# Decoder layer with linear attention, cross-attention, shared and routed top-4 experts

A Trainium2 kernel in raw Bass, and a series of changes to it. Each change is traced through the code, then its result is given.

The kernel runs 2048 tokens through attention, normalization and routing in four groups of 512, each engine looping over the groups on its own queue. SP loads inputs and weights. PE multiplies fp16 high and low parts into PSUM; ACT and DVE evacuate it, and with Pool they normalize and route. Pool scatters each token row into `xs` by expert, and a second loop takes tiles of 128 rows through the expert weights in two alternating slots `p`, adding results into `acc[p]`. A last loop sums the two accumulators and normalizes. Explicit semaphores order everything, waited on through `need`, `apart` and plain `wait_ge`.

## The inputs

The reference program's inputs, by name, type and shape:

~~~text
x: float32 [32, 64, 256]
ctx_512: float32 [32, 64, 64]
L0_attn_Wq: float32 [256, 256]
L0_attn_bq: float32 [256]
L0_attn_Wk: float32 [256, 256]
L0_attn_bk: float32 [256]
L0_attn_Wv: float32 [256, 256]
L0_attn_bv: float32 [256]
L0_attn_Wo: float32 [256, 256]
L0_attn_bo: float32 [256]
L0_xattn_Wc: float32 [256, 256]
L0_xattn_bc: float32 [256]
L0_ffn_router_w: float32 [16, 256]
L0_ffn_w_gate: float32 [16, 256, 176]
L0_ffn_w_up: float32 [16, 256, 176]
L0_ffn_w_down: float32 [16, 176, 256]
L0_ffn_sh_gate: float32 [256, 704]
L0_ffn_sh_up: float32 [256, 704]
L0_ffn_sh_down: float32 [704, 256]
L0_ffn_sh_gate_w: float32 [256, 1]
~~~

## The kernel

This version passes the check below. Parts that the changes do not touch are left out, as marked.

~~~python
from contextlib import ExitStack
import concourse.bass as bass
from concourse import mybir
F32, F16 = mybir.dt.float32, mybir.dt.float16
U32, I32 = mybir.dt.uint32, mybir.dt.int32
ALU = mybir.AluOpType
ACT = mybir.ActivationFunctionType
AX = mybir.AxisListType.X
P = 128
B, S, D = 32, 64, 256
N = B * S
KC = D // P
HD = 16
NG, HPG = 4, 4
C = NG * HD
VW = 2 * (HD + 1)
E, TOPK = 16, 4
IM, IS = 176, 704
IC = -(-IS // P)
W_SCALE = 64.0
W_BACK = 1.0 / W_SCALE
ATTN_EPS, LN_EPS, TOP_MIN = 1e-6, 1e-5, 1e-9
GROUPS = 4
GT = N // GROUPS
TQ = GT // P
GB = GT // S
EPG = E // GROUPS
ROW = D + E + 1
REGION = N + P
DUMP = E * REGION
NO_TOKEN = 1 << 20
W_PARTS = dict(q=KC * D, kv=KC * 2 * D, o=KC * D, c=KC * D, r=KC * (E + 1), gu=KC * 2 * IS, dn=IC * D)
# ... lines 33 to 36 left out
W_COLS = _n
W_PIECES = [(0, W_AT["o"]), (W_AT["o"], W_AT["gu"]), (W_AT["gu"], W_COLS)]
EG = KC * 2 * IM
EW = EG + KC * D
CF_PARTS = dict(ident=P, head_mask=P, decay_row=S, decay_col=1, slot=1, token=TQ, eps=1, iota=E,
                region=E, steps=E, upto=E * E, evens=P // 2)
CF_AT, _n = {}, 0
for _name, _cols in CF_PARTS.items():
    CF_AT[_name] = _n
    _n += _cols
CF_COLS = _n
RSQRT_STEPS = 3
RSQRT = 2 + 2 * RSQRT_STEPS
R_CHAIN = 31
PER = dict(
    ld_xT=16, ld_x=16, ld_ctx=16, ctx_in=16 * 2 * NG, ld_v=16 * NG, ld_exp=16 * EPG, st_acc=16,
    scattered=16 * TQ * TOPK,
    xT_hi=1, xT_lo=1, ctx_hi=1, ctx_lo=1, v_hi=1, v_lo=1, x_bo=1,
    q_proj=KC, q_relu=KC, q_decay=KC, kv_proj=TQ, kv_read=2 * TQ, k_relu=TQ,
    kv_state=GB, kv_masked=2 * GB, attn_nd=GB, attn_den=TQ, attn_rec=TQ, attn_div=TQ, attn_hi=TQ, attn_lo=TQ,
    wo_done=TQ, ln1_sum=TQ, ln1_stat=TQ, ln1_mv=TQ, ln1_rstd=TQ * RSQRT, x1_norm=TQ, x1_bc=TQ,
    x1T=TQ, x1T_hi=TQ, x1T_lo=TQ, s_done=GB, s_max=GB, m_T=GB, m_copied=GB, st_done=GB,
    exp_done=GB, e_hi=GB, e_lo=GB, pv_done=GB, pv_rec=GB, pv_norm=GB, aT=TQ, aT_hi=TQ, aT_lo=TQ,
    wc_done=TQ, ln2_sum=TQ, ln2_stat=TQ, ln2_mv=TQ, ln2_rstd=TQ * RSQRT, x2_norm=TQ,
    row_hi=TQ, row_lo=TQ, x2T=TQ, x2T_read=TQ, router=1, r_chain=R_CHAIN, r_exp=2, rank=1,
    g_done=IC, u_done=IC, silu=IC, h_mul=IC, h_hi=IC, h_lo=IC, down=TQ, acc_row=TQ,
    w_hi=EPG, w_lo=EPG,
)
SLOT_SEMS = ("xg_in", "xg_T", "xg_read", "meta", "e_gu", "e_silu", "e_mul", "e_hT", "e_hhi", "e_hlo",
             "e_y", "e_yw", "e_id", "e_add")
LAST_SEMS = ("f_in", "f_sum", "f_stat", "f_mv", "f_rstd", "f_out", "f_st")
ONCE_SEMS = ("ld_const", "ld_w0", "ld_w1", "ld_w2", "ld_ind", "setup", "ws_hi", "ws_lo", "st_zero", "t_chain", "t_rows",
             "t_tab", "st_pad", "waits_apart")
SETUP = 9
THREE = ((0, 0), (1, 0), (0, 1))
def chunk_rows(c):
    return min(P, IS - c * P)
def decoder_layer_program(nc, t, out):
    xs = nc.dram_tensor("xs_rows", [DUMP + P, ROW], F32, kind="Internal").ap()
    acc = [nc.dram_tensor(f"acc{p}", [N, D], F32, kind="Internal").ap() for p in range(2)]
    with ExitStack() as ctx:
        def sb(name, shape, dt=F32):
            return ctx.enter_context(nc.sbuf_tensor(name, shape, dt))
        def over(buffer, shape, dt=F32, at=0):
            cols = 1
            for n in shape[1:]:
                cols *= n
            cols = cols if dt != F16 else cols // 2
            view = buffer[0:shape[0], at:at + cols]
            if dt != F32:
                view = view.bitcast(dt)
            names = "abcde"[:len(shape) - 1]
            return view.rearrange(f"p ({' '.join(names)}) -> p {' '.join(names)}", **dict(zip(names, shape[1:])))
        w_stage = sb("w_stage", [P, W_COLS])
        w16 = sb("w16", [P, 2, W_COLS], F16)
        e_stage = sb("e_stage", [P, EW])
        e_w16 = sb("e_w16", [P, E, 2, EW], F16)
        cf = sb("cf", [P, CF_COLS])
        ch = sb("ch", [P, 3 * P], F16)
        bq_col = sb("bq_col", [P, KC])
        bias_rows = sb("bias_rows", [P, 4, D])
        bk_row, bv_row, bo_row, bc_row = (bias_rows[:, n, :] for n in range(4))
        def const(name):
            return cf[:, CF_AT[name]:CF_AT[name] + CF_PARTS[name]]
        ident, head_mask, decay_row = const("ident"), const("head_mask"), const("decay_row")
        id16, tri16, ones16 = ch[:, 0:P], ch[:, P:2 * P], ch[:, 2 * P:3 * P]
        def weight(name, part, chunk, lo, n):
            width = {"q": D, "kv": 2 * D, "o": D, "c": D, "r": E + 1, "gu": 2 * IS, "dn": D}[name]
            a = W_AT[name] + chunk * width + lo
            return w16[:, part, a:a + n]
# ... lines 107 to 185 left out
        TAB_ROW, TAB_PAD, TAB_LAPS = P, 2 * P, 2 * P + E
        tab = sb("tab", [1, TAB_LAPS + 1], I32)
        xg = over(xT[:, :, :].rearrange("p k n -> p (k n)"), [P, 2, ROW])
        xg16 = xg[:, :, 0:D].bitcast(F16)
        xgT = over(xT_then_x1T, [P, 2, 2 * KC, P], F16)
        ehT = over(xT_then_x1T, [P, 2, 2, KC, P], F16, at=2 * D)
        eh = over(queries_then_x2T, [P, 2, KC * P])
        ye = over(queries_then_x2T, [P, 2, D], at=2 * D)
        e_gate = over(w_stage, [P, 2, IM])
        meta = sb("meta", [P, 2, E + 1])
        ids = sb("ids", [P, 2], U32)
        fa = over(x1[:, :, :].rearrange("p q d -> p (q d)"), [P, 2, 2, D])
        fo = over(x_in[:, :, :].rearrange("p q d -> p (q d)"), [P, 2, D])
        fsum = over(x_in[:, :, :].rearrange("p q d -> p (q d)"), [P, 2, D], at=2 * D)
        fstat = sb("fstat", [P, 2, 6])
        fmv = sb("fmv", [P, 2, 2])
        frstd = sb("frstd", [P, 2])
        fhalf = sb("fhalf", [P, 2])
        bank = [ctx.enter_context(nc.psum_tensor(f"bank{k}", [P, 512], F32)) for k in range(8)]
        bP, bK, bN, bW, bT, bE = bank[0:2], bank[2:4], bank[4], bank[5], bank[6], bank[7]
        def half(b):
            return b[:, :].bitcast(F16)
        sems = {k: ctx.enter_context(nc.semaphore("s_" + k)) for k in (*PER, *ONCE_SEMS)}
        slot_sem = {k: [ctx.enter_context(nc.semaphore(f"s_{k}{p}")) for p in range(2)]
                    for k in (*SLOT_SEMS, *LAST_SEMS)}
        def need(eng, name, i, n=None):
            eng.wait_ge(sems[name], i * PER[name] + (PER[name] if n is None else n))
        def apart(eng, sem, value):
            eng.wait_ge(sem, value)
            eng.sem_inc(sems["waits_apart"], 1)
        def bc(ap, shape):
            return ap.broadcast_to(list(shape))
        block = ctx.enter_context(nc.Block())
        @block.sync
        def _(sp):
            def load_group(i, later):
                if later:
                    need(sp, "xT_hi", i, 0)
                    need(sp, "xT_lo", i, 0)
                sp.dma_start(xT[:, :, :], t["xT"][:, :, bass.ts(i, GT)].rearrange("k p n -> p k n")
                             ).then_inc(sems["ld_xT"], 16)
                if later:
                    apart(sp, sems["ctx_hi"], i * PER["ctx_hi"])
                    apart(sp, sems["ctx_lo"], i * PER["ctx_lo"])
                sp.dma_start(c_stage[:, :, :], t["ctxT"][:, bass.ts(i, GB), :]).then_inc(sems["ld_ctx"], 16)
                if later:
                    need(sp, "v_hi", i, 0)
                    need(sp, "v_lo", i, 0)
                for g in range(NG):
                    r, w = (g % 2) * S, (g % 2) * (HD + 1)
                    sp.dma_start(v_stage[r:r + S, :, g // 2, w:w + HD],
                                 t["ctx"][bass.ts(i, GB), :, g * HD:(g + 1) * HD].rearrange("b t d -> t b d")
                                 ).then_inc(sems["ld_v"], 16)
                if later:
                    need(sp, "ln2_sum", i, 0)
                sp.dma_start(x_in[:, :, :], t["x"][bass.ts(i, GT), :].rearrange("(q p) d -> p q d", p=P)
                             ).then_inc(sems["ld_x"], 16)
            def place_context(i):
                need(sp, "ctx_hi", i)
                need(sp, "ctx_lo", i)
                need(sp, "st_done", i, 0)
                for part in range(2):
                    for g in range(NG):
                        sp.dma_start(c16[g * HD:(g + 1) * HD, part, :, g * S:(g + 1) * S],
                                     c_parts[g * HD:(g + 1) * HD, part, :, :]).then_inc(sems["ctx_in"], 16)
            def load_experts(i):
                for n in range(EPG):
                    need(sp, "w_hi", i, n)
                    need(sp, "w_lo", i, n)
                    sp.dma_start(e_stage[:, :], t["e_w"][bass.ds(i * EPG + n, 1)].rearrange("a p c -> p (a c)")
                                 ).then_inc(sems["ld_exp"], 16)
            def store_group(i):
                need(sp, "acc_row", i)
                sp.dma_start(acc[0][bass.ts(i, GT), :].rearrange("(q p) d -> p q d", p=P), x2[:, :, :]
                             ).then_inc(sems["st_acc"], 16)
            sp.dma_start(cf[:, :], t["cf"]).then_inc(sems["ld_const"], 16)
            sp.dma_start(ch[:, :], t["ch"]).then_inc(sems["ld_const"], 16)
            sp.dma_start(bq_col[:, :], t["bq"]).then_inc(sems["ld_const"], 16)
            sp.dma_start(bias_rows[:, :, :].rearrange("p n d -> p (n d)"), t["biases"].partition_broadcast(P)
                         ).then_inc(sems["ld_const"], 16)
            def load_weights(n):
                a, b = W_PIECES[n]
                sp.dma_start(w_stage[:, a:b], t["w"][:, a:b]).then_inc(sems[f"ld_w{n}"], 16)
            load_weights(0)
            sp.wait_ge(sems["setup"], SETUP)
            load_group(0, False)
            for n in range(1, len(W_PIECES)):
                load_weights(n)
            sp.dma_start(c16[C:C + NG, 0, :, :], t["pick"]).then_inc(sems["ld_ind"], 16)
            sp.dma_start(acc[1].rearrange("(n p) d -> p n d", p=P),
                         bc(zeros[:, :].unsqueeze(1), [P, N // P, D])).then_inc(sems["st_zero"], 16)
            with sp.Fori(0, GROUPS - 1) as i:
                place_context(i)
                load_experts(i)
                load_group(i + 1, True)
                store_group(i)
            place_context(GROUPS - 1)
            load_experts(GROUPS - 1)
            store_group(GROUPS - 1)
            sp.wait_ge(sems["t_tab"], 1)
            sp.dma_start(xs[DUMP:DUMP + P, :], pad_row[:, :]).then_inc(sems["st_pad"], 16)
            for e in range(E):
                after = sp.value_load(tab[0:1, TAB_PAD + e:TAB_PAD + e + 1], min_val=0, max_val=DUMP - P)
                sp.dma_start(xs[bass.ds(after, P), :], pad_row[:, :]).then_inc(sems["st_pad"], 16)
            sp.wait_ge(sems["st_pad"], 16 * (E + 1))
            need(sp, "scattered", GROUPS - 1)
            laps = sp.value_load(tab[0:1, TAB_LAPS:TAB_LAPS + 1], min_val=0, max_val=P // 2 - 1)
            with sp.Fori(0, laps + 1) as j:
                for p in range(2):
                    first = sp.value_load(tab[0:1, bass.ds(TAB_ROW + 2 * j + p, 1)], min_val=0, max_val=DUMP)
                    sp.wait_ge(slot_sem["xg_T"][p], j)
                    sp.wait_ge(slot_sem["meta"][p], j)
                    sp.dma_start(xg[:, p, :], xs[bass.ds(first, P), :]).then_inc(slot_sem["xg_in"][p], 16)
            for p in range(2):
                apart(sp, slot_sem["e_add"][p], laps * 16 + 16)
            with sp.Fori(0, N // P // 2) as j:
                for p in range(2):
                    sp.wait_ge(slot_sem["f_sum"][p], j)
                    for a in range(2):
                        sp.dma_start(fa[:, p, a, :], acc[a][bass.ds(j * 2 * P + p * P, P), :]
                                     ).then_inc(slot_sem["f_in"][p], 16)
            for p in range(2):
                sp.wait_ge(slot_sem["f_st"][p], 16 * (N // P // 2))
        @block.tensor
        def _(pe):
            def three(out, lhs, rhs, chunks):
                steps = [(w, d, k) for k in range(chunks) for w, d in THREE]
                for n, (w, d, k) in enumerate(steps):
                    last = pe.matmul(out, lhs(w, d, k), rhs(w, d, k), start=n == 0, stop=n == len(steps) - 1)
                return last
            def q_projection(i):
                need(pe, "xT_hi", i)
                need(pe, "xT_lo", i)
                for c in range(KC):
                    if c == 0:
                        need(pe, "r_chain", i, 0)
                    else:
                        need(pe, "h_mul", i, 0)
                    three(bP[c][:, :], lambda w, d, k: weight("q", w, k, c * P, P),
                          lambda w, d, k: xT16[:, d, k, :], KC).then_inc(sems["q_proj"], 1)
            def kv_projection(i, q):
                if q < 2:
                    need(pe, "q_relu", i, q + 1)
                else:
                    need(pe, "kv_read", i, 2 * (q - 1))
                three(bP[q % 2][:, :], lambda w, d, k: xT16[:, d, k, q * P:(q + 1) * P],
                      lambda w, d, k: weight("kv", w, k, 0, 2 * D), KC).then_inc(sems["kv_proj"], 1)
            def kv_state(i, b):
                q, r = b // 2, (b % 2) * S
                need(pe, "k_relu", i, q + 1)
                need(pe, "kv_read", i, 2 * (q + 1))
                if b < 2:
                    need(pe, "h_mul", i, 0)
                else:
                    need(pe, "kv_masked", i, 2 * (b - 1))
                for c in range(KC):
                    last = pe.matmul(bK[b % 2][:, c * (P + 1):(c + 1) * (P + 1)], kb[r:r + S, q, c * P:(c + 1) * P],
                                     vb[r:r + S, q, c, :], start=True, stop=True)
                last.then_inc(sems["kv_state"], 1)
            def attention(i, b):
                need(pe, "kv_masked", i, 2 * (b + 1))
                if b == 0:
                    need(pe, "q_decay", i)
                    need(pe, "h_mul", i, 0)
                if b % 2 == 0 and b:
                    need(pe, "attn_div", i, b // 2)
                for m, state in enumerate((kv_m, k_sum)):
                    for c in range(KC):
                        a = m * D + c * P + (b % 2) * S
                        last = pe.matmul(bN[:, a:a + S], state[:, b % 2, c, :], qd[:, c, b * S:(b + 1) * S],
                                         start=True, stop=True)
                last.then_inc(sems["attn_nd"], 1)
            def attention_out(i, q):
                need(pe, "attn_hi", i, q + 1)
                need(pe, "attn_lo", i, q + 1)
                if q == 0:
                    need(pe, "acc_row", i, 0)
                else:
                    need(pe, "ln1_sum", i, q)
                three(bW[:, 0:D], lambda w, d, k: a16[:, q % 2, d, k, :],
                      lambda w, d, k: weight("o", w, k, 0, D), KC).then_inc(sems["wo_done"], 1)
            def x1_transposes(i, q):
                if q == 0:
                    need(pe, "acc_row", i, 0)
                else:
                    need(pe, "x1T_lo", i, q)
                apart(pe, sems["x1_norm"], i * PER["x1_norm"] + q + 1)
                for h in range(HPG):
                    last = pe.transpose(bT[0:C, h * P:(h + 1) * P], x1[:, q, h * C:(h + 1) * C], ident)
                last.then_inc(sems["x1T"], 1)
            def scores(i, b):
                q = b // 2
                need(pe, "x1T_hi", i, q + 1)
                if b == 0:
                    need(pe, "ctx_in", i)
                if b < 2:
                    need(pe, "kv_masked", i)
                else:
                    need(pe, "s_max", i, b - 1)
                for hp in range(2):
                    last = pe.matmul(bK[b % 2][:, hp * NG * S:(hp + 1) * NG * S],
                                     xh[0:C, 0, q, b % 2, hp * P:(hp + 1) * P], c16[0:C, 0, b, :],
                                     start=True, stop=True)
                last.then_inc(sems["s_done"], 1)
            def max_transposes(i, b):
                need(pe, "s_max", i, b + 1)
                if b == 0:
                    need(pe, "kv_read", i)
                else:
                    need(pe, "m_copied", i, b)
                for hp in range(2):
                    last = pe.transpose(half(bP[0])[0:NG, hp * P:(hp + 1) * P], m16[:, b % 2, hp * NG:(hp + 1) * NG], id16)
                last.then_inc(sems["m_T"], 1)
            def scores_T(i, b):
                q = b // 2
# ... lines 401 to 458 left out
            def router(i):
                need(pe, "m_copied", i)
                need(pe, "x2T_read", i)
                for q in range(TQ):
                    last = three(bP[0][:, q * (E + 1):(q + 1) * (E + 1)],
                                 lambda w, d, k: x2T16[:, d, k, q * P:(q + 1) * P],
                                 lambda w, d, k: weight("r", w, k, 0, E + 1), KC)
                last.then_inc(sems["router"], 1)
# ... lines 467 to 486 left out
            def shared_down(i, q):
# ... lines 488 to 499 left out
                last.then_inc(sems["down"], 1)
            pe.wait_ge(sems["ld_const"], 64)
            pe.wait_ge(sems["ws_hi"], len(W_PIECES))
            pe.wait_ge(sems["ws_lo"], len(W_PIECES))
# ... lines 504 to 545 left out
            def slot_transposes(j, p):
                pe.wait_ge(slot_sem["xg_in"][p], 16 * (j + 1))
                pe.wait_ge(slot_sem["xg_read"][p], j)
                for a in range(2 * KC):
                    last = pe.transpose(half((bT, bE)[p])[:, a * P:(a + 1) * P], xg16[:, p, a * P:(a + 1) * P], id16)
                last.then_inc(slot_sem["xg_T"][p], 1)
            def slot_up(j, p):
                e = pe.value_load(tab[0:1, bass.ds(2 * j + p, 1)], min_val=0, max_val=E - 1)
                pe.wait_ge(slot_sem["xg_read"][p], j + 1)
                pe.wait_ge(slot_sem["e_mul"][p], j)
                three(bP[p][:, 0:2 * IM], lambda w, d, k: xgT[:, p, d * KC + k, :],
                      lambda w, d, k: e_w16[:, bass.ds(e, 1), w, k * 2 * IM:(k + 1) * 2 * IM].rearrange("p a n -> p (a n)"),
                      KC).then_inc(slot_sem["e_gu"][p], 1)
            def slot_h_transposes(j, p):
                pe.wait_ge(slot_sem["e_mul"][p], j + 1)
                pe.wait_ge(slot_sem["e_hlo"][p], j)
                for k in range(KC):
                    last = pe.transpose(bK[p][:, k * P:(k + 1) * P], eh[:, p, k * P:(k + 1) * P], ident)
                last.then_inc(slot_sem["e_hT"][p], 1)
            def slot_down(j, p):
                e = pe.value_load(tab[0:1, bass.ds(2 * j + p, 1)], min_val=0, max_val=E - 1)
                pe.wait_ge(slot_sem["e_hhi"][p], j + 1)
                pe.wait_ge(slot_sem["e_hlo"][p], j + 1)
                pe.wait_ge(slot_sem["e_yw"][p], j)
                three((bN, bW)[p][:, 0:D], lambda w, d, k: ehT[:, p, d, k, :],
                      lambda w, d, k: e_w16[:, bass.ds(e, 1), w, EG + k * D:EG + (k + 1) * D].rearrange("p a n -> p (a n)"),
                      KC).then_inc(slot_sem["e_y"][p], 1)
            pe.wait_ge(sems["t_tab"], 1)
            need(pe, "acc_row", GROUPS - 1)
            need(pe, "w_hi", GROUPS - 1)
            need(pe, "w_lo", GROUPS - 1)
            laps = pe.value_load(tab[0:1, TAB_LAPS:TAB_LAPS + 1], min_val=0, max_val=P // 2 - 1)
            slot_transposes(0, 0)
            slot_up(0, 0)
            slot_transposes(0, 1)
            slot_up(0, 1)
            slot_h_transposes(0, 0)
            with pe.Fori(0, laps) as j:
                slot_transposes(j + 1, 0)
                slot_down(j, 0)
# ... lines 586 to 590 left out
                slot_h_transposes(j + 1, 0)
            slot_down(laps, 0)
            slot_h_transposes(laps, 1)
            slot_down(laps, 1)
        @block.scalar
        def _(act):
            def split_expert(i, n):
                act.wait_ge(sems["ld_exp"], i * PER["ld_exp"] + 16 * (n + 1))
                act.activation(e_w16[:, bass.ds(i * EPG + n, 1), 0, :].rearrange("p a c -> p (a c)"),
                               e_stage[:, :], ACT.Copy, scale=W_SCALE).then_inc(sems["w_hi"], 1)
            act.wait_ge(sems["ld_const"], 64)
            for n, (a, b) in enumerate(W_PIECES):
                act.wait_ge(sems[f"ld_w{n}"], 16)
                act.activation(w16[:, 0, a:b], w_stage[:, a:b], ACT.Copy, scale=W_SCALE).then_inc(sems["ws_hi"], 1)
            with act.Fori(0, GROUPS) as i:
# ... lines 606 to 615 left out
                need(act, "ctx_in", i, 0)
                act.activation(c_parts[:, 0, :, :], c_stage[:, :, :], ACT.Copy).then_inc(sems["ctx_hi"], 1)
                need(act, "ld_v", i)
                need(act, "pv_done", i, 0)
# ... lines 620 to 638 left out
                def x1T_hi(q):
                    need(act, "x1T", i, q + 1)
                    if q == 0:
                        need(act, "st_done", i, 0)
                    act.activation(xh[0:C, 0, q, :, :].rearrange("p b (h s) -> p h b s", h=HPG),
                                   bT[0:C, :].rearrange("p (h b s) -> p h b s", h=HPG, b=2), ACT.Copy
                                   ).then_inc(sems["x1T_hi"], 1)
# ... lines 646 to 696 left out
            def slot_silu(j, p):
                act.wait_ge(slot_sem["e_gu"][p], j + 1)
                act.wait_ge(slot_sem["e_mul"][p], j)
                act.activation(e_gate[:, p, :], bP[p][:, 0:IM], ACT.Silu, scale=W_BACK).then_inc(slot_sem["e_silu"][p], 1)
            def slot_h_hi(j, p):
                act.wait_ge(slot_sem["e_hT"][p], j + 1)
                act.wait_ge(slot_sem["e_y"][p], j)
                act.activation(ehT[:, p, 0, :, :], bK[p][:, 0:KC * P].rearrange("p (k n) -> p k n", k=KC), ACT.Copy
                               ).then_inc(slot_sem["e_hhi"][p], 1)
            def slot_weighted(j, p):
                e = act.value_load(tab[0:1, bass.ds(2 * j + p, 1)], min_val=0, max_val=E - 1)
                act.wait_ge(slot_sem["e_y"][p], j + 1)
                act.wait_ge(slot_sem["meta"][p], j + 1)
                act.wait_ge(slot_sem["e_add"][p], 16 * j)
                act.activation(ye[:, p, :], (bN, bW)[p][:, 0:D], ACT.Copy, scale=meta[:, p, bass.ds(e, 1)]
                               ).then_inc(slot_sem["e_yw"][p], 1)
            act.wait_ge(sems["t_tab"], 1)
            laps = act.value_load(tab[0:1, TAB_LAPS:TAB_LAPS + 1], min_val=0, max_val=P // 2 - 1)
            slot_silu(0, 0)
            slot_silu(0, 1)
            slot_h_hi(0, 0)
            with act.Fori(0, laps) as j:
                slot_weighted(j, 0)
                slot_silu(j + 1, 0)
# ... lines 721 to 723 left out
                slot_h_hi(j + 1, 0)
            slot_weighted(laps, 0)
            slot_h_hi(laps, 1)
            slot_weighted(laps, 1)
            with act.Fori(0, N // P // 2) as j:
                for p in range(2):
# ... lines 730 to 732 left out
        def _(dve):
            dve.memset(vb[:, :, :, P:P + 1], 1.0).then_inc(sems["setup"], 1)
            dve.memset(mask16[:, TQ, :], 0.0).then_inc(sems["setup"], 1)
            dve.wait_ge(sems["ld_const"], 64)
            dve.tensor_copy(token[:, :], const("token")).then_inc(sems["setup"], 1)
            dve.tensor_copy(count[:, :], const("region")).then_inc(sems["setup"], 1)
# ... lines 739 to 743 left out
            def split_expert(i, n):
                need(dve, "w_hi", i, n + 1)
                w = e_w16[:, bass.ds(i * EPG + n, 1), :, :].rearrange("p a s c -> p (a s) c")
                dve.scalar_tensor_tensor(w[:, 1, :], e_stage[:, :], W_SCALE, w[:, 0, :], ALU.mult,
                                         ALU.subtract).then_inc(sems["w_lo"], 1)
            def norm_stats(i, q, ln, total, stat, mv):
                need(dve, f"{ln}_sum", i, q + 1)
                dve.bn_stats(stat[:, q, :], total[:, q, :]).then_inc(sems[f"{ln}_stat"], 1)
                apart(dve, sems[f"{ln}_stat"], i * PER[f"{ln}_stat"] + q + 1)
                dve.bn_aggr(mv[:, q, :], stat[:, q, :]).then_inc(sems[f"{ln}_mv"], 1)
            with dve.Fori(0, GROUPS) as i:
# ... lines 755 to 799 left out
                def first_normed(q):
                    need(dve, "ln1_rstd", i, RSQRT * (q + 1))
                    need(dve, "ln1_mv", i, q + 1)
                    dve.tensor_scalar(x1[:, q, :], x1[:, q, :], mv1[:, q, 0:1], rstd1[:, q:q + 1], ALU.subtract,
                                      ALU.mult).then_inc(sems["x1_norm"], 1)
                for b in range(GB + 1):
                    if b < GB:
# ... lines 807 to 819 left out
                def x1T_lo(q):
                    need(dve, "x1T_hi", i, q + 1)
                    if q == 0:
                        need(dve, "st_done", i, 0)
                    dve.tensor_tensor(xh[0:C, 1, q, :, :].rearrange("p b (h s) -> p h b s", h=HPG),
                                      bT[0:C, :].rearrange("p (h b s) -> p h b s", h=HPG, b=2),
                                      xh[0:C, 0, q, :, :].rearrange("p b (h s) -> p h b s", h=HPG), ALU.subtract
                                      ).then_inc(sems["x1T_lo"], 1)
# ... lines 828 to 837 left out
                def second_normed(q):
                    need(dve, "ln2_rstd", i, RSQRT * (q + 1))
                    need(dve, "ln2_mv", i, q + 1)
                    dve.tensor_scalar(x2[:, q, :], x2[:, q, :], mv2[:, q, 0:1], rstd2[:, q:q + 1], ALU.subtract,
                                      ALU.mult).then_inc(sems["x2_norm"], 1)
                x1T_lo(0)
                for step in range(GB + 6):
                    if step % 2 == 0 and step // 2 + 1 < TQ:
                        x1T_lo(step // 2 + 1)
                    if step < GB:
                        need(dve, "s_done", i, step + 1)
                        if step >= 2:
                            need(dve, "m_T", i, step - 1)
                        with nc.allow_low_precision("any value near the maximum guards the softmax"):
                            dve.tensor_reduce(m16[:, step % 2, :], bK[step % 2][:, :].rearrange("p (a t) -> p a t", t=S),
                                              AX, ALU.max).then_inc(sems["s_max"], 1)
# ... lines 854 to 895 left out
                def link(instruction):
                    done[0] += 1
                    instruction.then_inc(sems["r_chain"], 1)
                    apart(dve, sems["r_chain"], i * PER["r_chain"] + done[0])
                need(dve, "router", i)
                link(dve.tensor_scalar(lg[:, :, :], bP[0][:, 0:TQ * (E + 1)].rearrange("p (q e) -> p q e", e=E + 1),
# ... lines 902 to 965 left out
            def tlink(instruction):
                tdone[0] += 1
                instruction.then_inc(sems["t_chain"], 1)
                dve.wait_ge(sems["t_chain"], tdone[0])
# ... lines 970 to 972 left out
            tlink(dve.tensor_reduce(tiles[:, :], more[:, :, :], AX, ALU.add))
            tlink(dve.tensor_tensor(tiles_to[:, :, :], bc(tiles[:, :].unsqueeze(1), [P, E, E]),
                                    const("upto").rearrange("p (a b) -> p a b", a=E), ALU.mult))
            tlink(dve.tensor_reduce(cum[:, :], tiles_to[:, :, :], AX, ALU.add))
            tlink(dve.tensor_scalar(passed[:, :], cum[:, :], const("slot"), None, ALU.is_le))
            tlink(dve.tensor_tensor(passed_t[:, :], passed[:, :], tiles[:, :], ALU.mult))
            tlink(dve.tensor_reduce(slot_f[:, 2:3], passed[:, :], AX, ALU.add))
            tlink(dve.tensor_reduce(slot_f[:, 3:4], passed_t[:, :], AX, ALU.add))
            tlink(dve.tensor_scalar(slot_f[:, 0:1], slot_f[:, 2:3], float(E - 1), None, ALU.min))
            tlink(dve.tensor_tensor(slot_f[:, 4:5], const("slot"), slot_f[:, 3:4], ALU.subtract))
            tlink(dve.tensor_scalar(slot_f[:, 5:6], slot_f[:, 4:5], float(P), None, ALU.mult))
            tlink(dve.scalar_tensor_tensor(slot_f[:, 1:2], slot_f[:, 2:3], float(REGION), slot_f[:, 5:6], ALU.mult,
                                           ALU.add))
            tlink(dve.tensor_scalar(evens_below[:, :], const("evens"), cum[:, E - 1:E], None, ALU.is_lt))
            tlink(dve.tensor_reduce(slot_f[:, 7:8], evens_below[:, :], AX, ALU.add))
            tlink(dve.tensor_copy(tab[0:1, TAB_PAD:TAB_PAD + E], count[0:1, :]))
            tlink(dve.tensor_copy(tab[0:1, TAB_LAPS:TAB_LAPS + 1], slot_f[0:1, 7:8]))
            tlink(dve.memset(eh[:, :, :], 0.0))
            assert tdone[0] == T_CHAIN
            dve.wait_ge(sems["t_rows"], 1)
            dve.tensor_copy(tab[0:1, 0:2 * P], bP[0][0:1, 0:2 * P]).then_inc(sems["t_tab"], 1)
            def slot_read(j, p):
                dve.wait_ge(slot_sem["xg_T"][p], j + 1)
                dve.wait_ge(slot_sem["e_gu"][p], j)
                dve.tensor_copy(xgT[:, p, :, :], half((bT, bE)[p])[:, 0:2 * KC * P].rearrange("p (a n) -> p a n", n=P)
                                ).then_inc(slot_sem["xg_read"][p], 1)
            def slot_product(j, p):
                dve.wait_ge(slot_sem["e_yw"][p], j)
                dve.wait_ge(slot_sem["e_id"][p], j)
                dve.tensor_copy(meta[:, p, :].bitcast(U32), xg[:, p, D:ROW].bitcast(U32)).then_inc(slot_sem["meta"][p], 1)
                dve.wait_ge(slot_sem["e_silu"][p], j + 1)
                dve.wait_ge(slot_sem["e_hT"][p], j)
                dve.scalar_tensor_tensor(eh[:, p, 0:IM], bP[p][:, IM:2 * IM], W_BACK, e_gate[:, p, :], ALU.mult, ALU.mult
                                         ).then_inc(slot_sem["e_mul"][p], 1)
            def slot_h_lo(j, p):
                dve.wait_ge(slot_sem["e_hhi"][p], j + 1)
                dve.tensor_tensor(ehT[:, p, 1, :, :], bK[p][:, 0:KC * P].rearrange("p (k n) -> p k n", k=KC),
                                  ehT[:, p, 0, :, :], ALU.subtract).then_inc(slot_sem["e_hlo"][p], 1)
            dve.wait_ge(sems["t_tab"], 1)
            laps = dve.value_load(tab[0:1, TAB_LAPS:TAB_LAPS + 1], min_val=0, max_val=P // 2 - 1)
            slot_read(0, 0)
            slot_product(0, 0)
            slot_read(0, 1)
            slot_product(0, 1)
            slot_h_lo(0, 0)
            with dve.Fori(0, laps) as j:
                slot_read(j + 1, 0)
                slot_product(j + 1, 0)
                slot_h_lo(j, 1)
                slot_read(j + 1, 1)
                slot_product(j + 1, 1)
                slot_h_lo(j + 1, 0)
            slot_h_lo(laps, 1)
            with dve.Fori(0, N // P // 2) as j:
                for p in range(2):
                    dve.wait_ge(slot_sem["f_in"][p], 32 * (j + 1))
                    dve.wait_ge(slot_sem["f_out"][p], j)
                    dve.tensor_tensor(fsum[:, p, :], fa[:, p, 0, :], fa[:, p, 1, :], ALU.add).then_inc(slot_sem["f_sum"][p], 1)
                    dve.wait_ge(slot_sem["f_sum"][p], j + 1)
                    dve.bn_stats(fstat[:, p, :], fsum[:, p, :]).then_inc(slot_sem["f_stat"][p], 1)
                    apart(dve, slot_sem["f_stat"][p], j + 1)
                    dve.bn_aggr(fmv[:, p, :], fstat[:, p, :]).then_inc(slot_sem["f_mv"][p], 1)
                for p in range(2):
# ... lines 1036 to 1040 left out
        def _(pool):
            def inverse_root(root, variance, minus_half, chain, before, ready, value):
                apart(pool, ready, value)
                pool.tensor_scalar(minus_half, variance, LN_EPS, -0.5, ALU.add, ALU.mult).then_inc(chain, 1)
                apart(pool, chain, before + 1)
                pool.tensor_scalar(root.bitcast(I32), minus_half.bitcast(I32), -0.5, ROOT_GUESS, ALU.mult, ALU.add
                                   ).then_inc(chain, 1)
                for n in range(RSQRT_STEPS):
                    apart(pool, chain, before + 2 + 2 * n)
                    pool.tensor_scalar(newton[:, :], root, root, minus_half, ALU.mult, ALU.mult).then_inc(chain, 1)
                    apart(pool, chain, before + 3 + 2 * n)
                    pool.tensor_scalar(root, newton[:, :], 1.5, root, ALU.add, ALU.mult).then_inc(chain, 1)
            pool.memset(c16[0:C, :, :, :], 0.0).then_inc(sems["setup"], 1)
# ... lines 1054 to 1062 left out
            with pool.Fori(0, GROUPS) as i:
# ... lines 1064 to 1066 left out
                for c in range(KC):
                    need(pool, "q_relu", i, c + 1)
                    queries = qd[:, c, :].rearrange("p (b s) -> p b s", s=S)
                    pool.tensor_tensor(queries, queries, bc(decay_row.unsqueeze(1), [P, GB, S]), ALU.mult
                                       ).then_inc(sems["q_decay"], 1)
                need(pool, "ctx_hi", i)
                need(pool, "ctx_in", i, 0)
                pool.tensor_tensor(c_parts[:, 1, :, :], c_stage[:, :, :], c_parts[:, 0, :, :], ALU.subtract
                                   ).then_inc(sems["ctx_lo"], 1)
                need(pool, "v_hi", i)
                need(pool, "pv_done", i, 0)
# ... lines 1078 to 1081 left out
                for q in range(TQ):
                    if q == 0:
                        need(pool, "x1_norm", i, 0)
                    inverse_root(rstd1[:, q:q + 1], mv1[:, q, 1:2], half1[:, q:q + 1], sems["ln1_rstd"],
                                 i * TQ * RSQRT + q * RSQRT, sems["ln1_mv"], i * TQ + q + 1)
                for q in range(TQ):
                    need(pool, "x1_norm", i, q + 1)
                    need(pool, "ln1_sum", i, q + 1)
                    pool.tensor_tensor(x_in[:, q, :], x1[:, q, :], bc_row, ALU.add).then_inc(sems["x1_bc"], 1)
# ... lines 1091 to 1094 left out
                        need(pool, "exp_done", i, b + 1)
                        if b >= 2:
                            need(pool, "pv_done", i, b - 1)
                        pool.tensor_tensor(e16[:, b % 2, 1, :, :], e32[:, b % 2, :, :], e16[:, b % 2, 0, :, :],
                                           ALU.subtract).then_inc(sems["e_lo"], 1)
                    if step >= 6 and step % 2 == 0 and step < GB + 6:
                        q = (step - 6) // 2
                        if q == 0:
                            need(pool, "x2_norm", i, 0)
                        inverse_root(rstd2[:, q:q + 1], mv2[:, q, 1:2], half2[:, q:q + 1], sems["ln2_rstd"],
                                     i * TQ * RSQRT + q * RSQRT, sems["ln2_mv"], i * TQ + q + 1)
                for q in range(TQ):
                    need(pool, "row_hi", i, q + 1)
                    pool.tensor_tensor(row16[:, q, D:2 * D], x2[:, q, :], row16[:, q, 0:D], ALU.subtract
                                       ).then_inc(sems["row_lo"], 1)
                need(pool, "r_chain", i)
                apart(pool, sems["row_lo"], (i + 1) * PER["row_lo"])
                for q in range(TQ):
                    for k in range(TOPK):
                        a = q * TOPK + k
                        pool.indirect_dma_start(xs, bass.IndirectOffsetOnAxis(ap=pos_u[:, a:a + 1], axis=0),
                                                row[:, q, :], None).then_inc(sems["scattered"], 16)
            need(pool, "st_acc", GROUPS - 1)
            pool.wait_ge(sems["st_zero"], 16)
            pool.wait_ge(sems["t_tab"], 1)
            laps = pool.value_load(tab[0:1, TAB_LAPS:TAB_LAPS + 1], min_val=0, max_val=P // 2 - 1)
            with pool.Fori(0, laps + 1) as j:
                for p in range(2):
                    apart(pool, slot_sem["e_add"][p], 16 * j)
                    apart(pool, slot_sem["meta"][p], j + 1)
                    pool.tensor_copy(ids[:, p:p + 1], meta[:, p, E:E + 1].bitcast(U32)).then_inc(slot_sem["e_id"][p], 1)
                    apart(pool, slot_sem["e_yw"][p], j + 1)
                    apart(pool, slot_sem["e_id"][p], j + 1)
                    pool.indirect_dma_start(acc[p], bass.IndirectOffsetOnAxis(ap=ids[:, p:p + 1], axis=0), ye[:, p, :],
                                            None, bounds_check=N - 1, oob_is_err=False, compute_op=ALU.add
                                            ).then_inc(slot_sem["e_add"][p], 16)
            with pool.Fori(0, N // P // 2) as j:
                for p in range(2):
                    pool.wait_ge(slot_sem["f_out"][p], j)
                    inverse_root(frstd[:, p:p + 1], fmv[:, p, 1:2], fhalf[:, p:p + 1], slot_sem["f_rstd"][p],
                                 j * RSQRT, slot_sem["f_mv"][p], j + 1)
ROOT_GUESS = float(0x5f3759df - (1 << 30) - (1 << 22))
R_SHIFT, R_MASK = 3, 17
T_CHAIN = 18
def constants():
    import numpy as np
    cf = {
        "ident": np.eye(P), "head_mask": np.kron(np.eye(P // HD), np.ones((HD, HD))),
        "decay_row": np.broadcast_to(np.exp(-np.arange(S, dtype=np.float32) / np.float32(S)), (P, S)),
        "decay_col": np.exp(-(np.arange(P, dtype=np.float32) % S) / np.float32(S))[:, None],
        "slot": np.arange(P)[:, None], "token": np.arange(P)[:, None] + P * np.arange(TQ),
        "eps": np.full((P, 1), ATTN_EPS), "iota": np.broadcast_to(np.arange(E), (P, E)),
        "region": np.broadcast_to(REGION * np.arange(E), (P, E)),
        "steps": np.broadcast_to(P * np.arange(E), (P, E)),
        "evens": np.broadcast_to(2 + 2 * np.arange(P // 2), (P, P // 2)),
        "upto": np.broadcast_to(np.tri(E).reshape(-1), (P, E * E)),
    }
    cf = np.concatenate([cf[name].astype(np.float32) for name in CF_PARTS], axis=1)
    ch = np.concatenate([np.eye(P), np.tri(P, k=-1).T, np.ones((P, P))], axis=1).astype(np.float16)
    pick = np.kron(np.eye(NG), np.ones(S)).astype(np.float16)
    return {"cf": cf, "ch": ch, "pick": np.ascontiguousarray(np.broadcast_to(pick[:, None, :], (NG, GB, NG * S)))}
def kernel(**inputs):
# ... lines 1157 to 1161 left out
    def chunks(w):
        n = -(-w.shape[0] // P)
        full = np.zeros((n * P, w.shape[1]), w.dtype)
        full[:w.shape[0]] = w
        return full.reshape(n, P, w.shape[1]).transpose(1, 0, 2).reshape(P, -1)
    def by_head(w, axis=-1):
        w = np.moveaxis(w, axis, 0)
        return np.moveaxis(w.reshape(NG, HPG, HD, -1).swapaxes(0, 1).reshape(w.shape), 0, axis)
# ... lines 1170 to 1193 left out
    args = {k: nc.dram_tensor(f"in_{k}", v.shape, mybir.dt.from_np(v.dtype), kind="ExternalInput").ap()
            for k, v in data.items()}
    out = nc.dram_tensor("out_0", (N, D), F32, kind="ExternalOutput").ap()
# ... lines 1197 to 1201 left out
~~~

## The check

Each version is built for the chip and then run in the instruction-level simulator with its race detector on. The run must end, and the outputs must be finite and agree with the reference within bounds. A version can fail by a data race (a PSUM bank conflict among them), a semaphore race, a deadlock, NaN or inf, wrong values, a read of memory that it has not written, or a refusal by the build. The simulator fills memory that was never written with NaN and refuses most reads of bytes that still belong to an earlier tile.

## Change 1, to the kernel above

This one passes the check and is taken as given; a later change starts from it.

~~~diff
--- before.py
+++ after.py
@@ -66,7 +66,7 @@
              "e_y", "e_yw", "e_id", "e_add")
 LAST_SEMS = ("f_in", "f_sum", "f_stat", "f_mv", "f_rstd", "f_out", "f_st")
 ONCE_SEMS = ("ld_const", "ld_w0", "ld_w1", "ld_w2", "ld_ind", "setup", "ws_hi", "ws_lo", "st_zero", "t_chain", "t_rows",
-             "t_tab", "st_pad", "waits_apart")
+             "t_tab", "st_pad")
 SETUP = 9
 THREE = ((0, 0), (1, 0), (0, 1))
 def chunk_rows(c):
@@ -211,8 +211,8 @@
         def need(eng, name, i, n=None):
             eng.wait_ge(sems[name], i * PER[name] + (PER[name] if n is None else n))
         def apart(eng, sem, value):
+            eng.wait_ge(sems["ld_const"], 64)
             eng.wait_ge(sem, value)
-            eng.sem_inc(sems["waits_apart"], 1)
         def bc(ap, shape):
             return ap.broadcast_to(list(shape))
         block = ctx.enter_context(nc.Block())
@@ -225,8 +225,8 @@
                 sp.dma_start(xT[:, :, :], t["xT"][:, :, bass.ts(i, GT)].rearrange("k p n -> p k n")
                              ).then_inc(sems["ld_xT"], 16)
                 if later:
-                    apart(sp, sems["ctx_hi"], i * PER["ctx_hi"])
-                    apart(sp, sems["ctx_lo"], i * PER["ctx_lo"])
+                    apart(sp, sems["ctx_hi"], i * PER["ctx_hi"] + 0)
+                    need(sp, "ctx_lo", i, 0)
                 sp.dma_start(c_stage[:, :, :], t["ctxT"][:, bass.ts(i, GB), :]).then_inc(sems["ld_ctx"], 16)
                 if later:
                     need(sp, "v_hi", i, 0)
@@ -241,8 +241,8 @@
                 sp.dma_start(x_in[:, :, :], t["x"][bass.ts(i, GT), :].rearrange("(q p) d -> p q d", p=P)
                              ).then_inc(sems["ld_x"], 16)
             def place_context(i):
-                need(sp, "ctx_hi", i)
-                need(sp, "ctx_lo", i)
+                apart(sp, sems["ctx_hi"], (i + 1) * PER["ctx_hi"])
+                apart(sp, sems["ctx_lo"], (i + 1) * PER["ctx_lo"])
                 need(sp, "st_done", i, 0)
                 for part in range(2):
                     for g in range(NG):
@@ -365,11 +365,11 @@
                 three(bW[:, 0:D], lambda w, d, k: a16[:, q % 2, d, k, :],
                       lambda w, d, k: weight("o", w, k, 0, D), KC).then_inc(sems["wo_done"], 1)
             def x1_transposes(i, q):
+                apart(pe, sems["x1_norm"], i * PER["x1_norm"] + q + 1)
                 if q == 0:
                     need(pe, "acc_row", i, 0)
                 else:
                     need(pe, "x1T_lo", i, q)
-                apart(pe, sems["x1_norm"], i * PER["x1_norm"] + q + 1)
                 for h in range(HPG):
                     last = pe.transpose(bT[0:C, h * P:(h + 1) * P], x1[:, q, h * C:(h + 1) * C], ident)
                 last.then_inc(sems["x1T"], 1)
~~~

## Change 2, to the kernel above

~~~diff
--- before.py
+++ after.py
@@ -241,8 +241,8 @@
                 sp.dma_start(x_in[:, :, :], t["x"][bass.ts(i, GT), :].rearrange("(q p) d -> p q d", p=P)
                              ).then_inc(sems["ld_x"], 16)
             def place_context(i):
-                need(sp, "ctx_hi", i)
-                need(sp, "ctx_lo", i)
+                apart(sp, sems["ctx_hi"], (i + 1) * PER["ctx_hi"])
+                apart(sp, sems["ctx_lo"], (i + 1) * PER["ctx_lo"])
                 need(sp, "st_done", i, 0)
                 for part in range(2):
                     for g in range(NG):
@@ -297,7 +297,7 @@
                     sp.wait_ge(slot_sem["meta"][p], j)
                     sp.dma_start(xg[:, p, :], xs[bass.ds(first, P), :]).then_inc(slot_sem["xg_in"][p], 16)
             for p in range(2):
-                apart(sp, slot_sem["e_add"][p], laps * 16 + 16)
+                sp.wait_ge(slot_sem["e_add"][p], laps * 16 + 16)
             with sp.Fori(0, N // P // 2) as j:
                 for p in range(2):
                     sp.wait_ge(slot_sem["f_sum"][p], j)
@@ -365,11 +365,11 @@
                 three(bW[:, 0:D], lambda w, d, k: a16[:, q % 2, d, k, :],
                       lambda w, d, k: weight("o", w, k, 0, D), KC).then_inc(sems["wo_done"], 1)
             def x1_transposes(i, q):
+                need(pe, "x1_norm", i, q + 1)
                 if q == 0:
                     need(pe, "acc_row", i, 0)
                 else:
                     need(pe, "x1T_lo", i, q)
-                apart(pe, sems["x1_norm"], i * PER["x1_norm"] + q + 1)
                 for h in range(HPG):
                     last = pe.transpose(bT[0:C, h * P:(h + 1) * P], x1[:, q, h * C:(h + 1) * C], ident)
                 last.then_inc(sems["x1T"], 1)
~~~

The change moves the ctx_hi and ctx_lo waits of place_context into apart, makes SP's final e_add waits plain, and puts a plain x1_norm wait first in x1_transposes. Two things are to be checked: whether both e_add semaphores reach laps * 16 + 16 before SP loads fa from acc, and whether x1[:, q] is written and bT is free before x1_transposes writes bT.

Pool's slot loop runs `laps + 1` times, and each lap issues one `indirect_dma_start` per `p` with `.then_inc(slot_sem["e_add"][p], 16)`. The total is 16 * (laps + 1) = `laps * 16 + 16`, exactly what SP waits for, first with p = 0 and then with p = 1. The Trainium skill's page "DMA: Bandwidth & Descriptors" states that the full 16 means all data landed and that a wait is served on the issuing sequencer before dispatch. Both plain waits precede the loop that loads `fa`, so each `acc[a]` is complete when read.

DVE's `first_normed(q)` writes `x1[:, q, :]` and increments `x1_norm`. `need(pe, "x1_norm", i, q + 1)` expands to i * 4 + q + 1, the same number the `apart` call used. For q > 0 the `x1T_lo` wait, i * 4 + q, covers DVE's read of `bT`, which itself waits for ACT's `x1T_hi` read. For q = 0 the `acc_row` wait of 4 * i is kept. All waits precede the first transpose, so swapping them leaves one unchanged condition.

Verdict: it passes the check.

Result: the version passed the check.

## Change 3, on top of change 2

This one passes the check and is taken as given; a later change starts from it.

~~~diff
--- before.py
+++ after.py
@@ -211,8 +211,9 @@
         def need(eng, name, i, n=None):
             eng.wait_ge(sems[name], i * PER[name] + (PER[name] if n is None else n))
         def apart(eng, sem, value):
+            value = eng.snap(value)
+            eng.wait_ge(sems["ld_const"], 64)
             eng.wait_ge(sem, value)
-            eng.sem_inc(sems["waits_apart"], 1)
         def bc(ap, shape):
             return ap.broadcast_to(list(shape))
         block = ctx.enter_context(nc.Block())
@@ -297,7 +298,7 @@
                     sp.wait_ge(slot_sem["meta"][p], j)
                     sp.dma_start(xg[:, p, :], xs[bass.ds(first, P), :]).then_inc(slot_sem["xg_in"][p], 16)
             for p in range(2):
-                sp.wait_ge(slot_sem["e_add"][p], laps * 16 + 16)
+                apart(sp, slot_sem["e_add"][p], laps * 16 + 16)
             with sp.Fori(0, N // P // 2) as j:
                 for p in range(2):
                     sp.wait_ge(slot_sem["f_sum"][p], j)
@@ -365,11 +366,11 @@
                 three(bW[:, 0:D], lambda w, d, k: a16[:, q % 2, d, k, :],
                       lambda w, d, k: weight("o", w, k, 0, D), KC).then_inc(sems["wo_done"], 1)
             def x1_transposes(i, q):
-                need(pe, "x1_norm", i, q + 1)
                 if q == 0:
                     need(pe, "acc_row", i, 0)
                 else:
                     need(pe, "x1T_lo", i, q)
+                apart(pe, sems["x1_norm"], i * PER["x1_norm"] + q + 1)
                 for h in range(HPG):
                     last = pe.transpose(bT[0:C, h * P:(h + 1) * P], x1[:, q, h * C:(h + 1) * C], ident)
                 last.then_inc(sems["x1T"], 1)
~~~

## Change 4, on top of change 3

~~~diff
--- before.py
+++ after.py
@@ -211,9 +211,8 @@
         def need(eng, name, i, n=None):
             eng.wait_ge(sems[name], i * PER[name] + (PER[name] if n is None else n))
         def apart(eng, sem, value):
-            value = eng.snap(value)
-            eng.wait_ge(sems["ld_const"], 64)
             eng.wait_ge(sem, value)
+            eng.sem_inc(sems["waits_apart"], 1)
         def bc(ap, shape):
             return ap.broadcast_to(list(shape))
         block = ctx.enter_context(nc.Block())
@@ -1121,11 +1120,11 @@
             laps = pool.value_load(tab[0:1, TAB_LAPS:TAB_LAPS + 1], min_val=0, max_val=P // 2 - 1)
             with pool.Fori(0, laps + 1) as j:
                 for p in range(2):
-                    apart(pool, slot_sem["e_add"][p], 16 * j)
                     apart(pool, slot_sem["meta"][p], j + 1)
+                    pool.wait_ge(slot_sem["e_add"][p], 16 * j)
                     pool.tensor_copy(ids[:, p:p + 1], meta[:, p, E:E + 1].bitcast(U32)).then_inc(slot_sem["e_id"][p], 1)
                     apart(pool, slot_sem["e_yw"][p], j + 1)
-                    apart(pool, slot_sem["e_id"][p], j + 1)
+                    pool.wait_ge(slot_sem["e_id"][p], j + 1)
                     pool.indirect_dma_start(acc[p], bass.IndirectOffsetOnAxis(ap=ids[:, p:p + 1], axis=0), ye[:, p, :],
                                             None, bounds_check=N - 1, oob_is_err=False, compute_op=ALU.add
                                             ).then_inc(slot_sem["e_add"][p], 16)
~~~

The change restores the waits_apart increment in apart without the snap and ld_const wait, and in Pool's slot loop swaps the meta and e_add waits and makes the e_add and e_id waits plain. Two things are to be checked: whether meta and the previous e_add both hold before tensor_copy rewrites ids, and whether e_id reaches j + 1 before indirect_dma_start reads ids.

DVE's `slot_product(j, p)` increments `meta[p]` once per lap, so j + 1 means that lap j's `meta[:, p, :]` is written. `e_add[p]` gains 16 per addition, so `16 * j` means that the j earlier additions, which read `ids[:, p:p + 1]`, have fully landed. `apart` for `meta` and `pool.wait_ge` for `e_add` both stand ahead of `tensor_copy`, so both hold before `ids` is rewritten. Swapping them closes no circle: `meta` at j + 1 needs `e_yw` and `e_id` at j, and ACT's `slot_weighted(j - 1, p)`, which gives that `e_yw`, needs `e_add` only at 16 * (j - 1); Pool raised `e_id` and `e_add` that far in earlier laps.

The copy increments `e_id` on completion, reaching j + 1 in lap j. `pool.wait_ge(slot_sem["e_id"][p], j + 1)` is the last wait before `indirect_dma_start`. It is needed on the same engine, since the Trainium skill's page "GPSIMD Engine Reference" says consecutive Pool instructions are no barrier between the cores. The copy is already issued when Pool waits, so the wait is met and all 128 ids are present.

Verdict: it passes the check.

Result: the version passed the check.

## Change 5, on top of change 1

~~~diff
--- before.py
+++ after.py
@@ -211,6 +211,7 @@
         def need(eng, name, i, n=None):
             eng.wait_ge(sems[name], i * PER[name] + (PER[name] if n is None else n))
         def apart(eng, sem, value):
+            value = eng.snap(value)
             eng.wait_ge(sems["ld_const"], 64)
             eng.wait_ge(sem, value)
         def bc(ap, shape):
@@ -998,7 +999,6 @@
                                 ).then_inc(slot_sem["xg_read"][p], 1)
             def slot_product(j, p):
                 dve.wait_ge(slot_sem["e_yw"][p], j)
-                dve.wait_ge(slot_sem["e_id"][p], j)
                 dve.tensor_copy(meta[:, p, :].bitcast(U32), xg[:, p, D:ROW].bitcast(U32)).then_inc(slot_sem["meta"][p], 1)
                 dve.wait_ge(slot_sem["e_silu"][p], j + 1)
                 dve.wait_ge(slot_sem["e_hT"][p], j)
~~~

The change makes apart snap its value before its two waits, and removes the e_id wait ahead of the meta copy in slot_product. Two things are to be checked: whether Pool's copy of meta[:, p, E:E + 1] into ids is finished before slot_product overwrites meta[:, p], and whether the snapped value equals the intended count at every call of apart.

In lap j Pool waits for `meta` at j + 1, copies `meta[:, p, E:E + 1]` into `ids[:, p:p + 1]` and raises `e_id` to j + 1. Take j = 0, p = 0. Before DVE overwrites `meta[:, 0, :]` in `slot_product(1, 0)`, the remaining wait there is `e_yw` at 1. ACT's `slot_weighted(0, 0)` gives that count after waiting for `e_y` at 1, `meta` at 1 and `e_add` at 0. `slot_read(1, 0)` adds `xg_T` at 2 and `e_gu` at 1, both counted by PE. None of these follows Pool's lap 0 copy; `e_add` at 16 * j reaches back only to lap j - 1.

Lap 1 exists, since 2048 * 4 rows fill at least 64 tiles of 128. DVE may thus write new rows' `meta` while Pool has yet to read the old token ids. The Trainium skill's "Trainium Architecture — The Big Picture" calls the engines independent processors, so only a semaphore could order the two.

`eng.snap(value)` stands directly before the waits and gives Pool j + 1 in lap j. That count is right, and the unordered write of `meta` remains.

Verdict: it fails with a data race.

Result: the version failed with a data race.

~~~text
RaceCondition: Single-core race (core 0)
WRITE(meta) without proper synchronization with prior op READ(meta) which is Pool instruction #420, but this WRITE is only synchronized with Pool instructions through #403.
Prior Instruction I-3476 :  PL TensorCopy wait:S[s_meta0]>=R[Pool_tmp_3473] out=[dt.uint32@ids_set:[[2, 128], [1, 1]]] in=[dt.uint32@meta_set+16:[[34, 128], [1, 1]]]  update:S[s_e_id0]++1
Current Instruction I-2961 : DVE TensorCopy wait:S[s_e_yw0]>=R[DVE_tmp_2956] out=[dt.uint32@meta_set:[[34, 128], [1, 17]]] in=[dt.uint32@xT_set+256:[[1024, 128], [1, 17]]]  update:S[s_meta0]++1
~~~
